# A change to a kernel

A Trainium2 kernel in raw Bass. Each change is traced through the code before it is run; then its result is given, and at the end why.

## The inputs

From the reference program:

~~~python
kernel_name = 'mk_xattn_ffn_d1_seqx_r8_81a49a'
~~~

The reference program's inputs, by name, type and shape:

~~~text
x: float32 [16, 128, 128]
ctx_1024: float32 [16, 120, 128]
L0_xattn_Wq: float32 [128, 128]
L0_xattn_bq: float32 [128]
L0_xattn_Wk: float32 [128, 128]
L0_xattn_bk: float32 [128]
L0_xattn_Wv: float32 [128, 128]
L0_xattn_bv: float32 [128]
L0_ffn_Wqkv: float32 [6, 128, 3072]
L0_ffn_q_scale: float32 [6, 64]
L0_ffn_k_scale: float32 [6, 64]
L0_ffn_Wo: float32 [6, 1024, 128]
L0_ffn_ln_g: float32 [6, 128]
L0_ffn_ln_b: float32 [6, 128]
L0_ffn_W1: float32 [6, 128, 682]
L0_ffn_b1: float32 [6, 682]
L0_ffn_W2: float32 [6, 341, 128]
L0_ffn_b2: float32 [6, 128]
~~~

## The kernel

This version passes the check below. Parts that the changes do not touch are left out, as marked.

~~~python
import numpy as np
import concourse.bass as bass
from concourse import mybir
from concourse.alu_op_type import AluOpType as ALU
F32 = mybir.dt.float32
BF16 = mybir.dt.bfloat16
F32R = mybir.dt.float32r
ACT = mybir.ActivationFunctionType
AX = mybir.AxisListType
P = 128
B = 16
CT = 120
L = 6
H = 16
E = 64
# ... lines 16 to 18 left out
FCH = 3
FC = 114
QUAD = 4
NQ = B // QUAD
UNITS = L * B
QUADS = L * NQ
# ... lines 25 to 29 left out
Q0, K0, Q1, K1, V0, V1 = range(6)
def head(g, k):
    return 8 * (g // 2) + 2 * k + g % 2
def constants():
    half = np.arange(0, E, 2, dtype=np.float32)
# ... lines 35 to 43 left out
    sign = np.where(np.arange(E) < E // 2, -1.0, 1.0).astype(np.float32)
# ... lines 45 to 50 left out
def build(nc, x_d, ctx_d, xw_d, xv_d, bv_d, wqkv_d, qk_scale_d, wo_d, w1_d, w2_d, vec_d, rope_d, const_d, out_d):
    def sb(name, shape, dt=F32):
        return nc.alloc_sbuf_tensor(name, shape, dt)
    x1 = sb("x1", [P, B, P])
    xr = sb("xr", [P, B, P])
    wqkv = sb("wqkv", [P, 3 * INNER])
    w_hi = sb("w_hi", [P, 3 * INNER], F32R)
    w_lo = sb("w_lo", [P, 3 * INNER], F32R)
    wo = sb("wo", [P, 8, P])
    w1 = sb("w1", [P, 2 * FCH, FC])
# ... lines 61 to 67 stand in the diff
    consts = sb("consts", [P, 2 * P])
    ident = consts[:, P:2 * P]
    ident16 = sb("ident16", [P, P], BF16)
    band16 = sb("band16", [P, 4, P], BF16)
# ... lines 72 to 95 left out
    mv = sb("mv", [P, 2, QUAD, 2])
    rstd = sb("rstd", [P, 2, QUAD])
    xsh = sb("xsh", [P, QUAD, P])
    xh = sb("xh", [P, QUAD, P])
# ... lines 100 to 106 stand in the diff
    bv = sb("bv", [1, P])
    ctx = sb("ctx", [CT, 2, QUAD, P])
    ctxT = sb("ctxT", [P, QUAD * CT])
    xq = sb("xq", [P, 2, QUAD * P])
# ... lines 111 to 129 stand in the diff
    rope_ready = sem("rope_ready")
    zeroed, exponent_ready = sem("zeroed"), sem("exponent_ready")
    w_hi_ready, w_ready = sems("w_hi_ready", 6), sems("w_ready", 6)
    xt_ps, xt_hi_ready, xt_ready = (sem(s) for s in ("xt_ps", "xt_hi_ready", "xt_ready"))
    qkv_ps = sems("qkv_ps", 6)
    sq_ready, ss_ready, rope_done, qk_added, tq_ps, tq_ready = (
        sems(s, 4) for s in ("sq_ready", "ss_ready", "rope_done", "qk_added", "tq_ps", "tq_ready"))
    ss_clamped, ln_done, rn_guess, rn_ready, k_ready, v_ready = (
        sems(s, 2) for s in ("ss_clamped", "ln_done", "rn_guess", "rn_ready", "k_ready", "v_ready"))
    s_ps, max_ready, bias_ready, rsum_ready = (sems(s, 2) for s in ("s_ps", "max_ready", "bias_ready", "rsum_ready"))
    exp_ready, pr_ready, pt_ps, pt_ready = (sems(s, 4) for s in ("exp_ready", "pr_ready", "pt_ps", "pt_ready"))
# ... lines 141 to 154 stand in the diff
        if live(s, lag):
            task(s - lag, *args)
    def due(s, lag, first=0, last=QUADS):
        return (s - lag) % QUAD == 0 and first <= (s - lag) // QUAD < last
    def run_quad(s, lag, task, *args):
        if due(s, lag):
            task((s - lag) // QUAD, *args)
    def run_input(s, lag, task):
        if due(s, lag, -NQ, QUADS - NQ):
            task((s - lag) // QUAD + NQ)
# ... lines 165 to 173 left out
    with block as block:
        @block.sync
        def _(sp):
# ... lines 177 to 182 left out
            for q in range(NQ):
                if q >= 2:
                    sp.wait_ge(c_tr_ps, 2 * (q - 2) + 2)
                sp.dma_start(ctx[:, q % 2], ctx_d[q * QUAD:(q + 1) * QUAD].rearrange("b t d -> t b d")).then_inc(ld_ctx[q % 2], 16)
                if q + 1 < NQ:
                    s = slice((q + 1) * QUAD, (q + 2) * QUAD)
                    sp.dma_start(x1[:, s, :], x_d[s].rearrange("b t d -> t b d")).then_inc(ld_x[q + 1], 16)
            def load_qkv(l):
                if l >= 1:
                    for c in range(6):
                        sp.wait_ge(w_ready[c], l)
                sp.dma_start(wqkv[:], wqkv_d[l]).then_inc(ld_qkv, 16)
            def load_scales(l):
                if l >= 1:
                    sp.wait_ge(rope_ready, 4 * l)
                sp.dma_start(qks[:], qk_scale_d[l].unsqueeze(0).broadcast_to([P, 2, E])).then_inc(ld_scale, 16)
            def load_wo(l):
                if l >= 1:
                    sp.wait_ge(y_ps, l * B)
                sp.dma_start(wo[:], wo_d[l]).then_inc(ld_wo, 16)
            def load_w1(l):
# ... lines 204 to 215 stand in the diff
                if f >= 1:
                    sp.wait_ge(f_xh, f)
# ... lines 218 to 243 stand in the diff
                sp.dma_start(out_d[s].rearrange("b t d -> t b d"), x1[:, s, :]).then_inc(stored, 16)
            sp.wait_ge(stored, 16 * NQ)
        @block.tensor
        def _(pe):
            mm, tr = nc.tensor.matmul, nc.tensor.transpose
            def cross_transpose(q):
                pe.wait_ge(c_xn, q + 1)
                for b in range(QUAD):
                    i = tr(ps[:, 0, b * P:(b + 1) * P], xh[:, b, :], ident)
# ... lines 253 to 257 left out
            def cross_project(q):
                pe.wait_ge(c_tr, 2 * q + 1)
                mm(ps[:, 2, :], xw[:, 0, :], xhT[:], start=True, stop=True).then_inc(c_qk_ps, 1)
                pe.wait_ge(c_tr, 2 * q + 2)
                mm(ps[:, 3, 0:QUAD * CT], xw[:, 1, :], ctxT[:], start=True, stop=True).then_inc(c_qk_ps, 1)
# ... lines 263 to 287 left out
            def bank_free(s, *users):
                for semaphore, lag in users:
                    if live(s, lag):
                        pe.wait_ge(semaphore, s - lag + 1)
                        return
            def bank_free_of_quad(s, semaphore, lag, per, before=0):
                if due(s, lag):
                    pe.wait_ge(semaphore, ((s - lag) // QUAD + 1) * per + before)
            def bank_free_of_input(s, lag):
                if due(s, lag, -NQ, QUADS - NQ):
                    pe.wait_ge(xt_ready, (s - lag) // QUAD + NQ + 1)
            def transpose_x(f):
                pe.wait_ge(x_final, f + 1)
                for b in range(QUAD):
                    i = tr(ps[:, X_BANK, b * P:(b + 1) * P], xr[:, f % NQ * QUAD + b, :], ident)
                i.then_inc(xt_ps, 1)
            def project(u, c):
                pe.wait_ge(xt_ready, u // QUAD + 1)
                if u % B == 0:
                    pe.wait_ge(w_ready[c], layer_of(u) + 1)
                w = slice(CHUNK_COLS[c], CHUNK_COLS[c] + 512)
                o = ps[:, QKV_BANK[c], :]
                mm(o, xt_hi[:, xslot(u), :], w_hi[:, w], start=True, stop=False)
                mm(o, xt_hi[:, xslot(u), :], w_lo[:, w], start=False, stop=False)
                mm(o, xt_lo[:, xslot(u), :], w_hi[:, w], start=False, stop=True).then_inc(qkv_ps[c], 1)
            def transpose_qk(u, c):
                pe.wait_ge(k_ready[c // 2] if c % 2 else qk_added[c], u + 1)
                for k in range(4):
                    i = tr(ps[:, TQ_BANK[c], k * P:(k + 1) * P], t1[:, c, k * P:(k + 1) * P], ident)
                i.then_inc(tq_ps[c], 1)
# ... lines 318 to 330 left out
            def transpose_p(u, g):
                pe.wait_ge(pr_ready[g], u + 1)
                for k in range(4):
                    i = tr(ps[:, TP_BANK[g], k * P:(k + 1) * P], pr[:, g, k, :], ident)
                i.then_inc(pt_ps[g], 1)
            def weigh_values(u, h2):
                pe.wait_ge(pt_ready[2 * h2], u + 1)
                pe.wait_ge(pt_ready[2 * h2 + 1], u + 1)
                pe.wait_ge(v_ready[h2], u + 1)
                for k in range(4):
                    for odd in range(2):
                        g = 2 * h2 + odd
                        h = head(g, k)
                        i = mm(ps[odd * E:odd * E + E, O_BANK[h2], k * P:(k + 1) * P], v[:, par(u), h * E:(h + 1) * E], pT[:, g, k, :],
                               start=True, stop=True)
                i.then_inc(o_ps[h2], 1)
            def output_projection(u):
                if u % B == 0:
                    pe.wait_ge(ld_wo, 16 * (layer_of(u) + 1))
                pe.wait_ge(o_ready[0], u + 1)
                pe.wait_ge(o_ready[1], u + 1)
                for c in range(8):
                    i = mm(ps[:, Y_BANK, 0:P], oT[:, par(u), c, :], wo[:, c, :], start=c == 0, stop=c == 7)
                i.then_inc(y_ps, 1)
            def ffn_transpose(f):
                pe.wait_ge(f_xh, f + 1)
# ... lines 357 to 375 stand in the diff
                    for c in range(FCH):
                        k = FC + 1 if c == 0 else FC
# ... lines 378 to 480 stand in the diff
            cross_project(0)
            for q in range(NQ):
                if q + 1 < NQ:
                    cross_transpose(q + 1)
# ... lines 485 to 488 left out
            pe.wait_ge(x_final, NQ)
            for s in range(FIRST_STEP, LAST_STEP):
                step(s)
        @block.scalar
        def _(act):
            A = nc.scalar.activation
            def cross_copy_inputs(q):
                act.wait_ge(c_tr_ps, 2 * q + 1)
                A(xhT[:], ps[:, 0, :], ACT.Copy).then_inc(c_tr, 1)
                act.wait_ge(c_tr_ps, 2 * q + 2)
                A(ctxT[:], ps[:, 1, 0:QUAD * CT], ACT.Copy).then_inc(c_tr, 1)
# ... lines 500 to 514 left out
            def copy_xt(f):
# ... lines 516 to 520 left out
            def square(u, c):
# ... lines 522 to 525 left out
            def upper_w(u, c):
# ... lines 527 to 532 left out
            def guess_norm(u, h2):
# ... lines 534 to 543 left out
            def copy_qk(u, c):
# ... lines 545 to 548 left out
            def exps(u, g):
# ... lines 550 to 554 left out
                for k in range(4):
                    h = 2 * k + odd
                    i = A(pr[:, g, k, :], ps[:, S_BANK[odd], k * P:(k + 1) * P], ACT.Exp, bias=nbias[:, h2, odd, k:k + 1],
                          scale=rn[:, par(u), h2, 0, h:h + 1], accum_out=psums[:, h2, odd, k:k + 1])
                i.then_inc(exp_ready[g], 1)
            def copy_pT(u, g):
# ... lines 561 to 563 left out
                A(pT[:, g].rearrange("p a q -> p (a q)"), ps[:, TP_BANK[g], :], ACT.Copy).then_inc(pt_ready[g], 1)
            def copy_o(u, h2):
                act.wait_ge(o_ps[h2], u + 1)
                A(oT[:, par(u), 4 * h2:4 * h2 + 4, :].rearrange("p a t -> p (a t)"), ps[:, O_BANK[h2], :], ACT.Copy).then_inc(o_ready[h2], 1)
            def ffn_upper(f):
                act.wait_ge(f_xhT, f + 1)
                A(xhT_hi[:], xhT[:], ACT.Copy).then_inc(f_hi, 1)
# ... lines 571 to 606 stand in the diff
            act.wait_ge(ld_const, 80)
            A(ident16[:], ident, ACT.Copy).then_inc(const_ready, 1)
            act.wait_ge(const_ready, 9)
            cross_copy_inputs(0)
# ... lines 611 to 619 left out
            for s in range(FIRST_STEP, LAST_STEP):
                step(s)
        @block.gpsimd
        def _(pool):
            G = nc.gpsimd
            G.memset(ones[:], 1.0).then_inc(const_ready, 1)
            G.memset(minus_half[:], -0.5).then_inc(exponent_ready, 1)
            G.memset(three_halves[:], 1.5).then_inc(const_ready, 1)
            G.memset(half_shift[:], 0.5 * float(np.log(LN_SHIFT))).then_inc(const_ready, 1)
            G.memset(xsh[0:1, :, E:P], 0.0).then_inc(const_ready, 1)
            def cross_power(n):
                pool.wait_ge(c_var, n + 1)
                G.tensor_scalar(rstd[:, n % 2, :], mv[:, n % 2, :, 1], EPS, None, ALU.add).then_inc(c_sum_eps, 1)
                pool.wait_ge(c_sum_eps, n + 1)
                G.tensor_tensor(rstd[:, n % 2, :], rstd[:, n % 2, :], minus_half[:], ALU.pow).then_inc(c_rstd, 1)
            def ffn_power(f):
                pool.wait_ge(f_var, f + 1)
# ... lines 637 to 646 stand in the diff
            def split_first_weights(c):
                w = slice(CHUNK_COLS[c], CHUNK_COLS[c] + 512)
                pool.wait_ge(ld_qkv, 16)
                G.tensor_copy(w_hi[:, w], wqkv[:, w]).then_inc(w_hi_ready[c], 1)
                pool.wait_ge(w_hi_ready[c], 1)
                G.tensor_tensor(w_lo[:, w], wqkv[:, w], w_hi[:, w], ALU.subtract).then_inc(w_ready[c], 1)
            def lower_w(u, c):
                if u % B == B - 1 and u + 1 < UNITS:
                    w = slice(CHUNK_COLS[c], CHUNK_COLS[c] + 512)
                    pool.wait_ge(w_hi_ready[c], layer_of(u) + 2)
                    G.tensor_tensor(w_lo[:, w], wqkv[:, w], w_hi[:, w], ALU.subtract).then_inc(w_ready[c], 1)
            def rotate(u, c):
                pool.wait_ge(rope_done[c], u + 1)
                G.tensor_tensor(t1[:, c, :], t1[:, c, :], t2[:, c, :], ALU.add).then_inc(qk_added[c], 1)
            def refine_norm(u, h2):
# ... lines 662 to 665 left out
                G.tensor_tensor(t, r, r, ALU.mult).then_inc(newton[h2], 1)
                pool.wait_ge(newton[h2], 3 * u + 1)
                G.tensor_tensor(t, t, s, ALU.mult).then_inc(newton[h2], 1)
                pool.wait_ge(newton[h2], 3 * u + 2)
                G.tensor_tensor(t, t, three_halves[:], ALU.add).then_inc(newton[h2], 1)
                pool.wait_ge(newton[h2], 3 * u + 3)
                G.tensor_tensor(r, r, t, ALU.mult).then_inc(rn_ready[h2], 1)
            def normalise_k(u, h2):
# ... lines 674 to 676 left out
                w = t1[:, c, :].rearrange("p (h e) -> p h e", h=8)
                G.tensor_tensor(w, w, rn[:, par(u), h2, 1, :].unsqueeze(2).broadcast_to([P, 8, E]), ALU.mult).then_inc(k_ready[h2], 1)
            def normalise_p(u, g):
                pool.wait_ge(rsum_ready[g // 2], u + 1)
# ... lines 681 to 702 stand in the diff
            pool.wait_ge(exponent_ready, 1)
            for n in range(2 * NQ):
                cross_power(n)
                if n in (3, 5, 6):
# ... lines 707 to 709 left out
            pool.wait_ge(const_ready, 9)
            for s in range(FIRST_STEP, LAST_STEP):
                step(s)
# ... lines 713 to 718 stand in the diff
            V.tensor_copy(xt_hi[E:P, :, 0:1], zeros[E:P, :].unsqueeze(2)).then_inc(const_ready, 1)
            V.tensor_copy(xt_lo[E:P, :, 0:1], zeros[E:P, :].unsqueeze(2)).then_inc(const_ready, 1)
            def aggregate(n):
                for b in range(QUAD):
                    i = V.bn_aggr(mv[:, n % 2, b, :], st[:, n % 2, b, :])
                return i
            def apply(dst, src, n):
                for b in range(QUAD):
                    i = V.tensor_scalar(dst(b), src(b), mv[:, n % 2, b, 0:1], rstd[:, n % 2, b:b + 1], ALU.subtract, ALU.mult)
                return i
            NORM_X, NORM_OUT = [0, 1, 2, 4], [3, 5, 6, 7]
            def cross_stats(src, n):
                for b in range(QUAD):
                    V.bn_stats(st[:, n % 2, b, :], src(b)).then_inc(c_stats, 1)
# ... lines 733 to 743 left out
            def cross_max(q):
# ... lines 745 to 748 left out
                V.tensor_scalar(nmax[:, 1, 0, :], nmax[:, 0, 0, :], float(P) ** -0.5, None, ALU.mult).then_inc(c_max, 1)
            def cross_normalise_p(q):
                dve.wait_ge(c_exp, 4 * q + 4)
                V.reciprocal(rsum[:, 0, 0, :], psums[:, 0, 0, :]).then_inc(c_sum, 1)
                dve.wait_ge(c_sum, q + 1)
                V.tensor_tensor(pr[:, 0, :, 0:CT], pr[:, 0, :, 0:CT], rsum[:, 0, 0, :].unsqueeze(2).broadcast_to([P, QUAD, CT]),
                                ALU.mult).then_inc(c_pn, 1)
            def cross_add(q):
                s = slice(q * QUAD, (q + 1) * QUAD)
                dve.wait_ge(c_o_ps, q + 1)
                V.tensor_tensor(x1[:, s, :], x1[:, s, :], ps[:, 7, :].rearrange("p (b d) -> p b d", b=QUAD), ALU.add).then_inc(c_x1, 1)
                dve.wait_ge(c_x1, q + 1)
                cross_stats(lambda b: x1[:, q * QUAD + b, :], NORM_OUT[q])
            def cross_normalise_out(q):
                n = NORM_OUT[q]
                dve.wait_ge(c_rstd, n + 1)
# ... lines 765 to 771 stand in the diff
                                    halves(qks[:, a, :])[:, ::-1, :], ALU.mult).then_inc(rope_ready, 1)
            def lower_xt(f):
                dve.wait_ge(xt_hi_ready, f + 1)
                s = slice(f % NQ * QUAD, f % NQ * QUAD + QUAD)
                x = ps[:, X_BANK, :].rearrange("p (b t) -> p b t", b=QUAD)
                V.tensor_tensor(xt_lo[0:E, s, :], x[0:E], xt_hi[0:E, s, :], ALU.subtract)
                V.tensor_tensor(xt_lo[E:P, s, 1:P], x[E:P, :, 0:P - 1], xt_hi[E:P, s, 1:P], ALU.subtract).then_inc(xt_ready, 1)
            def lower_w(u, c):
                if u % B == B - 1 and u + 1 < UNITS:
                    w = slice(CHUNK_COLS[c], CHUNK_COLS[c] + 512)
                    dve.wait_ge(w_hi_ready[c], layer_of(u) + 2)
                    V.tensor_tensor(w_lo[:, w], wqkv[:, w], w_hi[:, w], ALU.subtract).then_inc(w_ready[c], 1)
            def sum_squares(u, c):
# ... lines 785 to 787 left out
                V.tensor_reduce(ss[:, par(u), c // 2, c % 2, :], sq[:, c, :].rearrange("p (h e) -> p h e", h=8), AX.X,
                                ALU.add).then_inc(ss_ready[c], 1)
# ... lines 790 to 794 left out
            def rotary(u, c):
# ... lines 796 to 813 left out
            def copy_qk(u, c):
# ... lines 815 to 818 left out
            def row_max(u, h2):
# ... lines 820 to 825 left out
                V.tensor_tensor(nbias[:, h2], nmax[:, h2], rn[:, par(u), h2, 0, :].rearrange("p (k o) -> p o k", o=2),
                                ALU.mult).then_inc(bias_ready[h2], 1)
            def inverse_sum(u, h2):
                dve.wait_ge(exp_ready[2 * h2], u + 1)
                dve.wait_ge(exp_ready[2 * h2 + 1], u + 1)
                V.reciprocal(rsum[:, h2].rearrange("p o k -> p (o k)"),
                             psums[:, h2].rearrange("p o k -> p (o k)")).then_inc(rsum_ready[h2], 1)
            def copy_pT(u, g):
# ... lines 834 to 836 left out
                V.tensor_copy(pT[:, g].rearrange("p a q -> p (a q)"), ps[:, TP_BANK[g], :]).then_inc(pt_ready[g], 1)
            def copy_o(u, h2):
                dve.wait_ge(o_ps[h2], u + 1)
                V.tensor_copy(oT[:, par(u), 4 * h2:4 * h2 + 4, :].rearrange("p a t -> p (a t)"), ps[:, O_BANK[h2], :]).then_inc(o_ready[h2], 1)
            def add_residual(u):
                dve.wait_ge(y_ps, u + 1)
# ... lines 843 to 849 stand in the diff
                aggregate(f).then_inc(f_var, 1)
            def ffn_normalise(f):
# ... lines 852 to 913 stand in the diff
            cross_stats_x(0)
            cross_stats_x(1)
            cross_normalise_x(0)
            dve.wait_ge(ld_const, 80)
            V.tensor_copy(band16[:], consts[:, 0:P].unsqueeze(1).broadcast_to([P, 4, P])).then_inc(const_ready, 1)
# ... lines 919 to 933 left out
def kernel(**inputs):
# ... lines 935 to 941 left out
    w2 = np.zeros((L, FCH * FC, P), np.float32)
# ... lines 943 to 946 left out
    vec = np.zeros((L, P, 2 + 2 * FCH), np.float32)
# ... lines 948 to 968 left out
    args = [nc.dram_tensor(k, w.shape, F32, kind="ExternalInput").ap() for k, w in arrays.items()]
# ... lines 970 to 973 left out
~~~

## The check

Each version is built for the chip and then run in the instruction-level simulator with its race detector on. The run must end, and the outputs must be finite and agree with the reference within bounds. A version can fail by a data race, a semaphore race, a deadlock, NaN or inf, wrong values, a read of memory that it has not written, or a refusal by the build. The simulator fills memory that was never written with NaN and refuses most reads of bytes that still belong to an earlier tile.

## Change 1, to the kernel above

~~~diff
--- before.py
+++ after.py
@@ -61,7 +61,7 @@
     w1_hi = sb("w1_hi", [P, 2 * FCH, FC], F32R)
     w1_lo = sb("w1_lo", [P, 2 * FCH, FC], F32R)
     w2 = sb("w2", [FC + 1, FCH, P])
-    vec = sb("vec", [P, 2 + 2 * FCH])
+    vec = sb("vec", [P, L, 2 + 2 * FCH])
     qks = sb("qks", [P, 2, E])
     rope_base = sb("rope_base", [P, 4, E])
     rope = sb("rope", [P, 2, 4, E])
@@ -100,7 +100,7 @@
     xhT = sb("xhT", [P, QUAD * P])
     xhT_hi = sb("xhT_hi", [P, QUAD * P], F32R)
     xhT_lo = sb("xhT_lo", [P, QUAD * P], F32R)
-    gate = sb("gate", [FC, 2, QUAD * P])
+    gate = sb("gate", [FC, FCH, QUAD * P])
     hT = sb("hT", [FC + 1, FCH, QUAD * P])
     xw = sb("xw", [P, 3, P])
     xvec = sb("xvec", [P, 2])
@@ -111,19 +111,20 @@
     xk = sb("xk", [P, 2, QUAD * CT])
     xvv = sb("xvv", [CT, 2, QUAD, P])
     ps = nc.alloc_psum_tensor("ps", [P, 8, 512], F32)
-    QKV_BANK = [1, 0, 1, 0, 0, 0]
-    TQ_BANK = [4, 4, 5, 5]
-    TP_BANK = [5, 4, 4, 5]
-    O_BANK = [7, 7]
-    Y_BANK, D_BANK, X_BANK, XH_BANK = 7, 6, 6, 4
+    QKV_BANK = [1, 0, 1, 0, 0, 1]
+    TQ_BANK = [4, 4, 5, 4]
+    TP_BANK = [4, 5, 4, 5]
+    GATE_BANK = [1, 1, 0]
+    VALUE_BANK = [1, 0, 1]
+    O_BANK = [7, 6]
+    Y_BANK, D_BANK, X_BANK, XH_BANK = 7, 6, 6, 5
     S_BANK = [2, 3]
-    GATE_BANK, VALUE_BANK = 0, 1
     def sem(name):
         return nc.alloc_semaphore(name)
     def sems(name, n):
         return [sem(f"{name}{k}") for k in range(n)]
-    ld_const, ld_qkv, ld_scale, ld_wo, ld_w1, ld_ffn = (
-        sem(s) for s in ("ld_const", "ld_qkv", "ld_scale", "ld_wo", "ld_w1", "ld_ffn"))
+    ld_const, ld_qkv, ld_scale, ld_wo, ld_w1, ld_w2, ld_vec = (
+        sem(s) for s in ("ld_const", "ld_qkv", "ld_scale", "ld_wo", "ld_w1", "ld_w2", "ld_vec"))
     ld_x = [sem(f"ld_x{q}") for q in range(NQ)]
     ld_ctx = [sem(f"ld_ctx{q}") for q in range(2)]
     const_ready, x_final = sem("const_ready"), sem("x_final")
@@ -141,14 +142,14 @@
     o_ps, o_ready = sems("o_ps", 2), sems("o_ready", 2)
     y_ps, x_updated = sem("y_ps"), sem("x_updated")
     newton = sems("newton", 2)
-    f_shifted, f_stats, f_var, f_sum, f_rstd, f_xh, f_xhT_ps, f_xhT, f_h_ps, f_gate, f_h, f_y_ps = (
-        sem("f_" + s) for s in ("shifted", "stats", "var", "sum", "rstd", "xh", "xhT_ps", "xhT", "h_ps", "gate", "h", "y_ps"))
+    f_shifted, f_half, f_stats, f_var, f_sum, f_rstd, f_xh, f_xhT_ps, f_xhT, f_g_ps, f_v_ps, f_gate, f_h, f_y_ps = (
+        sem("f_" + s) for s in ("shifted", "half", "stats", "var", "sum", "rstd", "xh", "xhT_ps", "xhT", "g_ps", "v_ps", "gate", "h", "y_ps"))
     c_stats, c_var, c_sum_eps, c_rstd, c_xn, c_tr_ps, c_tr, c_qk_ps, c_qk, c_s_ps, c_max, c_exp, c_sum, c_pn, c_pT_ps, c_pT, c_o_ps, c_x1 = (
         sem("c_" + s) for s in ("stats", "var", "sum_eps", "rstd", "xn", "tr_ps", "tr", "qk_ps", "qk", "s_ps", "max", "exp", "sum", "pn",
                                 "pT_ps", "pT", "o_ps", "x1"))
     f_hi, f_lo, w1_hi_ready, w1_ready = sem("f_hi"), sem("f_lo"), sem("w1_hi_ready"), sem("w1_ready")
     final_sum, stored = sem("final_sum"), sem("stored")
-    FIRST_STEP, LAST_STEP = -4, 108
+    FIRST_STEP, LAST_STEP = -7, 102
     def live(s, lag):
         return 0 <= s - lag < UNITS
     def run(s, lag, task, *args):
@@ -204,12 +205,10 @@
                 if l >= 1:
                     sp.wait_ge(w1_ready, l)
                 sp.dma_start(w1[:], w1_d[l]).then_inc(ld_w1, 16)
-            def load_rest(l):
+            def load_w2(l):
                 if l >= 1:
                     sp.wait_ge(f_y_ps, l * NQ)
-                    sp.wait_ge(f_h, l * NQ * FCH)
-                sp.dma_start(w2[:], w2_d[l]).then_inc(ld_ffn, 16)
-                sp.dma_start(vec[:], vec_d[l]).then_inc(ld_ffn, 16)
+                sp.dma_start(w2[:], w2_d[l]).then_inc(ld_w2, 16)
             def shift_tokens(f):
                 s = slice(f % NQ * QUAD, f % NQ * QUAD + QUAD)
                 sp.wait_ge(x_updated, f * QUAD + QUAD)
@@ -218,26 +217,26 @@
                 else:
                     sp.wait_ge(const_ready, 9)
                 sp.dma_start(xsh[1:P, :, E:P], xr[0:P - 1, s, E:P]).then_inc(f_shifted, 16)
-                sp.dma_start(xsh[:, :, 0:E], xr[:, s, 0:E]).then_inc(f_shifted, 16)
             load_qkv(0)
             load_scales(0)
             load_wo(0)
             load_w1(0)
-            load_rest(0)
+            load_w2(0)
+            sp.dma_start(vec[:], vec_d.rearrange("l p v -> p l v")).then_inc(ld_vec, 16)
             for l in range(L):
+                if l + 1 < L:
+                    load_scales(l + 1)
+                shift_tokens(NQ * l)
                 if l >= 1:
-                    load_rest(l)
+                    load_w2(l)
+                shift_tokens(NQ * l + 1)
                 if l + 1 < L:
                     load_qkv(l + 1)
-                    load_scales(l + 1)
-                shift_tokens(NQ * l)
-                shift_tokens(NQ * l + 1)
-                if l + 1 < L:
                     load_w1(l + 1)
                 shift_tokens(NQ * l + 2)
+                shift_tokens(NQ * l + 3)
                 if l + 1 < L:
                     load_wo(l + 1)
-                shift_tokens(NQ * l + 3)
             for q in range(NQ):
                 sp.wait_ge(final_sum, q + 1)
                 s = slice(q * QUAD, (q + 1) * QUAD)
@@ -357,19 +356,25 @@
                 for b in range(QUAD):
                     i = tr(ps[:, XH_BANK, b * P:(b + 1) * P], xh[:, b, :], ident)
                 i.then_inc(f_xhT_ps, 1)
-            def ffn_up(f, c):
-                if f % NQ == 0 and c == 0:
+            def ffn_up_gate(f, c):
+                if f % NQ == 0:
                     pe.wait_ge(w1_ready, f // NQ + 1)
-                if c == 0:
-                    pe.wait_ge(f_lo, f + 1)
-                for o, cc in ((ps[0:FC, GATE_BANK, :], FCH + c), (ps[0:FC, VALUE_BANK, :], c)):
-                    mm(o, w1_hi[:, cc, :], xhT_hi[:], start=True, stop=False)
-                    mm(o, w1_lo[:, cc, :], xhT_hi[:], start=False, stop=False)
-                    i = mm(o, w1_hi[:, cc, :], xhT_lo[:], start=False, stop=True)
-                i.then_inc(f_h_ps, 1)
+                pe.wait_ge(f_lo, f + 1)
+                o = ps[0:FC, GATE_BANK[c], :]
+                mm(o, w1_hi[:, FCH + c, :], xhT_hi[:], start=True, stop=False)
+                mm(o, w1_lo[:, FCH + c, :], xhT_hi[:], start=False, stop=False)
+                mm(o, w1_hi[:, FCH + c, :], xhT_lo[:], start=False, stop=True).then_inc(f_g_ps, 1)
+            def ffn_up_value(f, c):
+                if f % NQ == 0:
+                    pe.wait_ge(w1_ready, f // NQ + 1)
+                pe.wait_ge(f_lo, f + 1)
+                o = ps[0:FC, VALUE_BANK[c], :]
+                mm(o, w1_hi[:, c, :], xhT_hi[:], start=True, stop=False)
+                mm(o, w1_lo[:, c, :], xhT_hi[:], start=False, stop=False)
+                mm(o, w1_hi[:, c, :], xhT_lo[:], start=False, stop=True).then_inc(f_v_ps, 1)
             def ffn_down(f):
                 if f % NQ == 0:
-                    pe.wait_ge(ld_ffn, 32 * (f // NQ + 1))
+                    pe.wait_ge(ld_w2, 16 * (f // NQ + 1))
                 pe.wait_ge(f_h, (f + 1) * FCH)
                 for b in range(QUAD):
                     o = ps[:, D_BANK, b * P:(b + 1) * P]
@@ -378,103 +383,115 @@
                         i = mm(o, hT[0:k, c, b * P:(b + 1) * P], w2[0:k, c, :], start=c == 0, stop=c == FCH - 1)
                 i.then_inc(f_y_ps, 1)
             def step(s):
+                if live(s, 3):
+                    bank_free(s, (o_ready[0], 3))
+                    output_projection(s - 3)
+                if live(s, 1):
+                    bank_free(s, (pt_ready[2], 3), (tq_ready[K1], 2))
+                    transpose_qk(s - 1, Q0)
+                if live(s, 2):
+                    bank_free(s, (pt_ready[3], 3), (tq_ready[Q1], 2))
+                    transpose_p(s - 2, 1)
+                if live(s, 1):
+                    bank_free(s, (rope_done[K1], 1))
+                    project(s - 1, V0)
+                if due(s, 8):
+                    bank_free(s, (pt_ready[1], 2), (pt_ready[3], 3), (pt_ready[3], 4), (pt_ready[3], 5))
+                    ffn_transpose((s - 8) // QUAD)
                 if live(s, 1):
                     bank_free(s, (tq_ready[Q0], 1))
-                    bank_free_of_quad(s, f_xhT, 7, 1)
                     transpose_qk(s - 1, K0)
                 if live(s, 0):
-                    bank_free(s, (rope_done[Q1], 1))
-                    bank_free_of_quad(s, f_h, 8, FCH, -1)
+                    bank_free(s, (v_ready[1], 2), (rope_done[Q1], 1))
                     project(s - 0, Q0)
-                if live(s, 1):
-                    bank_free(s, (v_ready[1], 2), (rope_done[K1], 1))
-                    bank_free_of_quad(s, f_h, 8, FCH, -1)
-                    project(s - 1, V0)
+                if live(s, 0):
+                    bank_free(s, (v_ready[0], 1))
+                    project(s - 0, K0)
                 if live(s, 1):
                     bank_free(s, (exp_ready[2], 2))
                     bank_free(s, (exp_ready[3], 2))
                     scores(s - 1, 0)
-                if live(s, 0):
-                    bank_free(s, (v_ready[0], 1))
-                    project(s - 0, K0)
-                if live(s, 1):
-                    bank_free(s, (pt_ready[0], 2))
-                    transpose_qk(s - 1, Q1)
+                if due(s, 8):
+                    bank_free(s, (rope_done[Q0], 0), (v_ready[1], 2), (v_ready[1], 3), (v_ready[1], 4), (v_ready[1], 5))
+                    ffn_up_gate((s - 8) // QUAD, 0)
+                if due(s, 8):
+                    bank_free(s, (rope_done[Q0], 0), (v_ready[1], 2), (v_ready[1], 3), (v_ready[1], 4), (v_ready[1], 5))
+                    bank_free_of_quad(s, f_gate, 8, FCH, -2)
+                    ffn_up_gate((s - 8) // QUAD, 1)
                 if live(s, 2):
                     bank_free(s, (tq_ready[K0], 1), (pt_ready[2], 3))
-                    transpose_p(s - 2, 1)
-                if live(s, 3):
-                    bank_free(s, (o_ready[1], 3))
-                    output_projection(s - 3)
+                    transpose_p(s - 2, 0)
+                if live(s, 1):
+                    bank_free(s, (pt_ready[1], 2))
+                    bank_free_of_quad(s, f_xhT, 8, 1)
+                    transpose_qk(s - 1, Q1)
+                if live(s, 0):
+                    bank_free(s, (rope_done[Q0], 0))
+                    bank_free_of_quad(s, f_gate, 8, FCH, -1)
+                    bank_free_of_quad(s, f_gate, 8, FCH, -2)
+                    project(s - 0, Q1)
+                if live(s, 1):
+                    bank_free(s, (pt_ready[0], 2), (tq_ready[K0], 1))
+                    transpose_qk(s - 1, K1)
                 if due(s, 8):
-                    bank_free(s, (rope_done[K0], 0), (v_ready[0], 1), (v_ready[1], 2), (v_ready[1], 3), (v_ready[1], 4), (v_ready[1], 5))
-                    bank_free_of_quad(s, f_h, 8, FCH, -1)
-                    bank_free_of_quad(s, f_h, 8, FCH, -2)
-                    bank_free(s, (rope_done[Q0], 0), (rope_done[Q1], 1), (rope_done[Q1], 2), (rope_done[Q1], 3), (rope_done[Q1], 4), (rope_done[Q1], 5))
-                    bank_free_of_quad(s, f_h, 12, FCH)
-                    ffn_up((s - 8) // QUAD, 2)
-                if live(s, 1):
-                    bank_free(s, (tq_ready[Q1], 1))
-                    transpose_qk(s - 1, K1)
-                if due(s, 7):
-                    bank_free(s, (rope_done[K0], 0), (v_ready[0], 1), (v_ready[1], 2), (v_ready[1], 3), (v_ready[1], 4))
-                    bank_free(s, (rope_done[Q0], 0), (rope_done[Q1], 1), (rope_done[Q1], 2), (rope_done[Q1], 3), (rope_done[Q1], 4))
-                    bank_free_of_quad(s, f_h, 11, FCH)
-                    bank_free_of_quad(s, f_h, 11, FCH, -1)
-                    ffn_up((s - 7) // QUAD, 0)
-                if live(s, 2):
-                    bank_free(s, (pt_ready[1], 2), (tq_ready[K0], 1))
-                    transpose_p(s - 2, 2)
+                    bank_free(s, (rope_done[K0], 0), (v_ready[0], 1), (v_ready[0], 2), (v_ready[0], 3), (v_ready[0], 4), (v_ready[0], 5))
+                    bank_free_of_quad(s, f_h, 12, FCH, -1)
+                    bank_free_of_quad(s, f_gate, 12, FCH)
+                    ffn_up_gate((s - 8) // QUAD, 2)
+                if due(s, 9, -NQ, QUADS - NQ):
+                    bank_free(s, (o_ready[1], 3), (o_ready[1], 4), (o_ready[1], 5), (o_ready[1], 6))
+                    bank_free_of_quad(s, x_final, 9, 1, NQ)
+                    transpose_x((s - 9) // QUAD + NQ)
+                if due(s, 8):
+                    bank_free(s, (rope_done[Q1], 0), (v_ready[1], 2), (v_ready[1], 3), (v_ready[1], 4), (v_ready[1], 5))
+                    bank_free_of_quad(s, f_gate, 8, FCH, -1)
+                    bank_free_of_quad(s, f_gate, 8, FCH, -2)
+                    ffn_up_value((s - 8) // QUAD, 0)
                 if live(s, 2):
                     bank_free(s, (x_updated, 3))
                     weigh_values(s - 2, 0)
+                if due(s, 8):
+                    bank_free(s, (rope_done[K0], 0), (v_ready[0], 1), (v_ready[0], 2), (v_ready[0], 3), (v_ready[0], 4), (v_ready[0], 5))
+                    bank_free_of_quad(s, f_gate, 8, FCH)
+                    bank_free_of_quad(s, f_h, 12, FCH, -1)
+                    ffn_up_value((s - 8) // QUAD, 1)
+                if live(s, 2):
+                    bank_free(s, (tq_ready[Q1], 1), (pt_ready[1], 2))
+                    bank_free_of_quad(s, f_xhT, 8, 1)
+                    transpose_p(s - 2, 3)
+                if live(s, 2):
+                    bank_free(s, (tq_ready[K1], 1), (pt_ready[0], 2))
+                    transpose_p(s - 2, 2)
+                if due(s, 8):
+                    bank_free(s, (rope_done[Q1], 0), (v_ready[1], 2), (v_ready[1], 3), (v_ready[1], 4), (v_ready[1], 5))
+                    bank_free_of_quad(s, f_h, 8, FCH, -2)
+                    bank_free_of_quad(s, f_gate, 8, FCH, -1)
+                    bank_free_of_quad(s, f_gate, 8, FCH, -2)
+                    ffn_up_value((s - 8) // QUAD, 2)
+                if live(s, 0):
+                    bank_free(s, (rope_done[K0], 0))
+                    bank_free_of_quad(s, f_h, 8, FCH, -1)
+                    bank_free_of_quad(s, f_gate, 8, FCH)
+                    project(s - 0, K1)
+                if live(s, 2):
+                    bank_free(s, (o_ready[1], 3))
+                    bank_free_of_input(s, 9)
+                    bank_free_of_quad(s, x_final, 9, 1, NQ)
+                    weigh_values(s - 2, 1)
                 if live(s, 1):
                     bank_free(s, (exp_ready[0], 1))
                     bank_free(s, (exp_ready[1], 1))
                     scores(s - 1, 1)
-                if live(s, 0):
-                    bank_free(s, (rope_done[K0], 0))
-                    bank_free_of_quad(s, f_h, 7, FCH, -2)
+                if live(s, 1):
+                    bank_free(s, (rope_done[Q1], 0), (v_ready[1], 2))
                     bank_free_of_quad(s, f_h, 8, FCH)
-                    project(s - 0, K1)
-                if live(s, 0):
-                    bank_free(s, (rope_done[Q0], 0))
-                    bank_free_of_quad(s, f_h, 7, FCH, -2)
-                    bank_free_of_quad(s, f_h, 8, FCH)
-                    project(s - 0, Q1)
-                if live(s, 2):
-                    bank_free(s, (tq_ready[K1], 1), (pt_ready[0], 2))
-                    transpose_p(s - 2, 3)
-                if live(s, 0):
-                    bank_free(s, (pt_ready[2], 2), (tq_ready[K0], 1))
-                    transpose_qk(s - 0, Q0)
-                if due(s, 12, -NQ, QUADS - NQ):
-                    bank_free_of_quad(s, x_final, 12, 1, NQ)
-                    bank_free_of_input(s, 16)
-                    transpose_x((s - 12) // QUAD + NQ)
-                if due(s, 10):
-                    bank_free_of_input(s, 14)
-                    bank_free_of_quad(s, x_final, 14, 1, NQ)
-                    ffn_down((s - 10) // QUAD)
-                if live(s, 1):
-                    bank_free(s, (pt_ready[3], 2), (tq_ready[K1], 1))
-                    transpose_p(s - 1, 0)
-                if due(s, 6):
-                    bank_free(s, (tq_ready[Q0], 0), (pt_ready[2], 2), (pt_ready[2], 3))
-                    ffn_transpose((s - 6) // QUAD)
-                if live(s, 1):
-                    bank_free(s, (rope_done[K1], 0), (v_ready[0], 1))
+                    bank_free_of_quad(s, f_h, 8, FCH, -2)
+                    bank_free_of_quad(s, f_gate, 8, FCH, -1)
+                    bank_free_of_quad(s, f_gate, 8, FCH, -2)
                     project(s - 1, V1)
-                if due(s, 7):
-                    bank_free(s, (v_ready[1], 1), (rope_done[K1], 0), (v_ready[1], 2), (v_ready[1], 3), (v_ready[1], 4))
-                    bank_free_of_quad(s, f_h, 7, FCH, -2)
-                    bank_free(s, (rope_done[Q1], 0), (rope_done[Q1], 1), (rope_done[Q1], 2), (rope_done[Q1], 3), (rope_done[Q1], 4))
-                    bank_free_of_quad(s, f_h, 11, FCH)
-                    bank_free_of_quad(s, f_h, 11, FCH, -1)
-                    ffn_up((s - 7) // QUAD, 1)
-                if live(s, 2):
-                    bank_free(s, (o_ready[0], 2))
-                    weigh_values(s - 2, 1)
+                if due(s, 8):
+                    bank_free(s, (o_ready[1], 2), (o_ready[1], 3), (o_ready[1], 4), (o_ready[1], 5))
+                    ffn_down((s - 8) // QUAD)
             pe.wait_ge(ld_const, 80)
             pe.wait_ge(const_ready, 9)
             cross_transpose(0)
@@ -571,36 +588,38 @@
             def ffn_gate(f, c):
                 if c == 0:
                     nc.scalar.preload_act_table(ACT.Gelu)
-                j = f * FCH + c
-                act.wait_ge(f_h_ps, j + 1)
-                A(gate[:, j % 2, :], ps[0:FC, GATE_BANK, :], ACT.Gelu, bias=vec[0:FC, 2 + FCH + c:3 + FCH + c]).then_inc(f_gate, 1)
+                act.wait_ge(f_g_ps, f * FCH + c + 1)
+                if f >= 1:
+                    act.wait_ge(f_h, (f - 1) * FCH + c + 1)
+                A(gate[:, c, :], ps[0:FC, GATE_BANK[c], :], ACT.Gelu, bias=vec[0:FC, f // NQ, 2 + FCH + c:3 + FCH + c]).then_inc(f_gate, 1)
                 if c == FCH - 1:
                     nc.scalar.preload_act_table_set("natural_log_exp_and_others")
             def step(s):
-                run_quad(s, 8, ffn_gate, 1)
-                run_quad(s, 7, ffn_upper)
+                run(s, 1, guess_norm, 1)
+                run(s, 2, copy_pT, 1)
+                run(s, 2, exps, 2)
+                run(s, 1, copy_qk, K0)
+                run(s, 1, upper_w, V0)
+                run_quad(s, 8, ffn_upper)
                 run(s, 0, square, Q0)
                 run(s, 0, upper_w, Q0)
-                run(s, 2, copy_pT, 0)
-                run(s, 1, guess_norm, 1)
-                run(s, 1, upper_w, V0)
                 run(s, 0, square, K0)
                 run(s, 0, upper_w, K0)
+                run_quad(s, 8, ffn_gate, 0)
+                run_quad(s, 8, ffn_gate, 1)
+                run(s, 2, copy_pT, 0)
                 run(s, 1, copy_qk, Q1)
+                run(s, 1, exps, 0)
+                run(s, 0, square, Q1)
+                run(s, 0, upper_w, Q1)
+                run_quad(s, 8, ffn_gate, 2)
+                run_input(s, 9, copy_xt)
                 run(s, 1, exps, 1)
-                run(s, 1, exps, 0)
-                run_input(s, 13, copy_xt)
-                run_quad(s, 8, ffn_gate, 2)
-                run_quad(s, 7, ffn_gate, 0)
-                run(s, 2, copy_pT, 2)
+                run(s, 2, copy_pT, 3)
                 run(s, 0, guess_norm, 0)
+                run(s, 2, copy_o, 0)
                 run(s, 0, square, K1)
                 run(s, 0, upper_w, K1)
-                run(s, 0, square, Q1)
-                run(s, 0, upper_w, Q1)
-                run(s, 2, copy_pT, 3)
-                run(s, 0, copy_qk, Q0)
-                run(s, 1, exps, 2)
                 run(s, 1, copy_v, 1)
                 run(s, 1, upper_w, V1)
                 run(s, 1, exps, 3)
@@ -637,10 +656,17 @@
                 G.tensor_scalar(rstd[:, f % 2, :], mv[:, f % 2, :, 1], EPS, None, ALU.add).then_inc(f_sum, 1)
                 pool.wait_ge(f_sum, f + 1)
                 G.tensor_tensor(rstd[:, f % 2, :], rstd[:, f % 2, :], minus_half[:], ALU.pow).then_inc(f_rstd, 1)
+            def copy_half(f):
+                s = slice(f % NQ * QUAD, f % NQ * QUAD + QUAD)
+                pool.wait_ge(x_updated, f * QUAD + QUAD)
+                if f >= 1:
+                    pool.wait_ge(f_xh, f)
+                G.tensor_copy(xsh[:, :, 0:E], xr[:, s, 0:E]).then_inc(f_half, 1)
             def split_w1(l):
                 pool.wait_ge(ld_w1, 16 * (l + 1))
                 if l >= 1:
-                    pool.wait_ge(f_h_ps, l * NQ * FCH)
+                    pool.wait_ge(f_g_ps, l * NQ * FCH)
+                    pool.wait_ge(f_v_ps, l * NQ * FCH)
                 G.tensor_copy(w1_hi[:], w1[:]).then_inc(w1_hi_ready, 1)
                 pool.wait_ge(w1_hi_ready, l + 1)
                 G.tensor_tensor(w1_lo[:], w1[:], w1_hi[:], ALU.subtract).then_inc(w1_ready, 1)
@@ -681,22 +707,23 @@
                 w = pr[:, g]
                 G.tensor_tensor(w, w, rsum[:, g // 2, g % 2, :].unsqueeze(2).broadcast_to([P, 4, P]), ALU.mult).then_inc(pr_ready[g], 1)
             def step(s):
+                run(s, 1, refine_norm, 0)
+                run(s, 2, normalise_p, 1)
+                run(s, 1, normalise_k, 0)
+                run(s, 1, refine_norm, 1)
+                run(s, 2, lower_w, V1)
+                run_quad(s, 7, ffn_power)
+                run(s, 2, normalise_p, 3)
+                run_quad(s, 6, copy_half)
+                run(s, 1, rotate, K1)
+                run(s, 1, lower_w, K1)
+                run(s, 1, normalise_k, 1)
+                run(s, 0, rotate, Q0)
+                run(s, 2, normalise_p, 2)
+                run(s, 0, rotate, Q1)
                 run(s, 0, rotate, K0)
                 run(s, 0, lower_w, K0)
-                run(s, 2, normalise_p, 3)
-                run(s, 0, rotate, Q0)
-                run_quad(s, 6, ffn_power)
                 run(s, 1, normalise_p, 0)
-                run(s, 0, refine_norm, 0)
-                run(s, 1, normalise_p, 1)
-                run(s, 0, normalise_k, 0)
-                run(s, 0, rotate, K1)
-                run(s, 0, lower_w, K1)
-                run(s, 0, rotate, Q1)
-                run(s, 1, lower_w, V1)
-                run(s, 0, refine_norm, 1)
-                run(s, 0, normalise_k, 1)
-                run(s, 1, normalise_p, 2)
                 for l in range(L):
                     if at(s, 5, l):
                         split_w1(l)
@@ -713,6 +740,8 @@
         @block.vector
         def _(dve):
             V = nc.vector
+            def halves(t):
+                return t.rearrange("p (a e) -> p a e", a=2)
             V.memset(zeros[:], 0.0).then_inc(zeroed, 1)
             V.memset(hT[96:FC + 1, 0, :], 1.0).then_inc(const_ready, 1)
             dve.wait_ge(zeroed, 1)
@@ -765,7 +794,6 @@
                 apply(lambda b: xr[:, q * QUAD + b, :], lambda b: x1[:, q * QUAD + b, :], n).then_inc(x_final, 1)
             def rope_tables(l):
                 dve.wait_ge(ld_scale, 16 * l + 16)
-                halves = lambda t: t.rearrange("p (a e) -> p a e", a=2)
                 for a in range(2):
                     V.tensor_tensor(rope[:, l % 2, 2 * a, :], rope_base[:, 2 * a, :], qks[:, a, :], ALU.mult).then_inc(rope_ready, 1)
                     V.tensor_tensor(halves(rope[:, l % 2, 2 * a + 1, :]), halves(rope_base[:, 2 * a + 1, :]),
@@ -843,7 +871,8 @@
                 x = xr[:, xslot(u), :]
                 V.tensor_tensor(x, x, ps[:, Y_BANK, 0:P], ALU.add).then_inc(x_updated, 1)
             def ffn_stats(f):
-                dve.wait_ge(f_shifted, 32 * (f + 1))
+                dve.wait_ge(f_shifted, 16 * (f + 1))
+                dve.wait_ge(f_half, f + 1)
                 for b in range(QUAD):
                     V.bn_stats(st[:, f % 2, b, :], xsh[:, b, :]).then_inc(f_stats, 1)
                 dve.wait_ge(f_stats, 4 * (f + 1))
@@ -852,62 +881,66 @@
                 dve.wait_ge(f_rstd, f + 1)
                 if f >= 1:
                     dve.wait_ge(f_xhT_ps, f)
-                apply(lambda b: xh[:, b, :], lambda b: xsh[:, b, :], f).then_inc(f_xh, 1)
+                for b in range(QUAD):
+                    i = V.scalar_tensor_tensor(out=xh[:, b, :], in0=xsh[:, b, :], scalar=mv[:, f % 2, b, 0:1],
+                                               in1=rstd[:, f % 2, b:b + 1].broadcast_to([P, P]),
+                                               op0=ALU.subtract, op1=ALU.mult)
+                i.then_inc(f_xh, 1)
             def ffn_affine(f):
-                if f % NQ == 0:
-                    dve.wait_ge(ld_ffn, 32 * (f // NQ + 1))
+                if f == 0:
+                    dve.wait_ge(ld_vec, 16)
+                l = f // NQ
                 dve.wait_ge(f_xhT_ps, f + 1)
-                V.tensor_scalar(xhT[:], ps[:, XH_BANK, :], vec[:, 0:1], vec[:, 1:2], ALU.mult, ALU.add).then_inc(f_xhT, 1)
+                V.tensor_scalar(xhT[:], ps[:, XH_BANK, :], vec[:, l, 0:1], vec[:, l, 1:2], ALU.mult, ALU.add).then_inc(f_xhT, 1)
             def ffn_lower(f):
                 dve.wait_ge(f_hi, f + 1)
                 V.tensor_tensor(xhT_lo[:], xhT[:], xhT_hi[:], ALU.subtract).then_inc(f_lo, 1)
             def ffn_gated(f, c):
-                j = f * FCH + c
-                dve.wait_ge(f_gate, j + 1)
-                V.scalar_tensor_tensor(out=hT[0:FC, c, :], in0=ps[0:FC, VALUE_BANK, :], scalar=vec[0:FC, 2 + c:3 + c],
-                                       in1=gate[:, j % 2, :], op0=ALU.add, op1=ALU.mult).then_inc(f_h, 1)
+                dve.wait_ge(f_gate, f * FCH + c + 1)
+                dve.wait_ge(f_v_ps, f * FCH + c + 1)
+                V.scalar_tensor_tensor(out=hT[0:FC, c, :], in0=ps[0:FC, VALUE_BANK[c], :], scalar=vec[0:FC, f // NQ, 2 + c:3 + c],
+                                       in1=gate[:, c, :], op0=ALU.add, op1=ALU.mult).then_inc(f_h, 1)
             def ffn_residual(f):
                 s = slice(f % NQ * QUAD, f % NQ * QUAD + QUAD)
                 dve.wait_ge(f_y_ps, f + 1)
-                V.tensor_tensor(xr[:, s, :], xr[:, s, :], ps[:, D_BANK, :].rearrange("p (b d) -> p b d", b=QUAD),
-                                ALU.add).then_inc(x_final, 1)
+                x = xr[:, s, :]
+                V.tensor_tensor(x, x, ps[:, D_BANK, :].rearrange("p (b d) -> p b d", b=QUAD), ALU.add).then_inc(x_final, 1)
                 if f >= QUADS - NQ:
                     dve.wait_ge(x_final, NQ + f + 1)
-                    V.tensor_tensor(x1[:, s, :], x1[:, s, :], xr[:, s, :], ALU.add).then_inc(final_sum, 1)
+                    V.tensor_tensor(x1[:, s, :], x1[:, s, :], x, ALU.add).then_inc(final_sum, 1)
             def step(s):
-                run_input(s, 15, lower_xt)
-                run_quad(s, 7, ffn_stats)
+                run_quad(s, 8, ffn_normalise)
+                run(s, 1, sum_squares, K1)
                 run(s, 2, row_max, 1)
                 run(s, 1, rotary, K1)
-                run(s, 3, copy_o, 0)
-                run_quad(s, 7, ffn_normalise)
-                run(s, 1, rotary, Q1)
-                run(s, 1, lower_w, Q1)
-                run_quad(s, 7, ffn_affine)
-                run(s, 1, sum_squares, Q1)
-                run(s, 1, sum_squares, K1)
-                run_quad(s, 8, ffn_gated, 1)
-                run(s, 1, copy_qk, K0)
-                run(s, 3, copy_o, 1)
                 run(s, 1, clamp_norm, 1)
+                run(s, 1, copy_qk, Q0)
+                run_quad(s, 7, ffn_stats)
                 run(s, 1, copy_v, 0)
+                run_quad(s, 8, ffn_affine)
+                run_quad(s, 9, ffn_residual)
+                run(s, 3, add_residual)
+                run(s, 2, inverse_sum, 1)
+                run(s, 1, lower_w, V0)
+                run_quad(s, 8, ffn_lower)
                 run(s, 0, rotary, Q0)
                 run(s, 0, lower_w, Q0)
                 run(s, 1, row_max, 0)
-                run_quad(s, 7, ffn_lower)
-                run(s, 2, inverse_sum, 1)
+                run(s, 0, sum_squares, K0)
                 run(s, 0, rotary, K0)
-                run(s, 2, copy_pT, 1)
-                run(s, 1, lower_w, V0)
-                run(s, 3, add_residual)
-                run(s, 0, sum_squares, K0)
                 run(s, 1, copy_qk, K1)
+                run(s, 0, rotary, Q1)
+                run(s, 0, lower_w, Q1)
+                run_quad(s, 8, ffn_gated, 0)
+                run(s, 2, copy_pT, 2)
+                run_input(s, 9, lower_xt)
                 run(s, 0, sum_squares, Q0)
-                run_quad(s, 11, ffn_residual)
+                run_quad(s, 8, ffn_gated, 1)
                 run(s, 0, clamp_norm, 0)
+                run_quad(s, 8, ffn_gated, 2)
                 run(s, 1, inverse_sum, 0)
-                run_quad(s, 7, ffn_gated, 0)
-                run_quad(s, 8, ffn_gated, 2)
+                run(s, 0, sum_squares, Q1)
+                run(s, 2, copy_o, 1)
                 for l in range(1, L):
                     if at(s, -8, l):
                         rope_tables(l)
~~~

### Trace

1. Hunks in order.
 - `vec` becomes [P, L, 8] and `gate` becomes [FC, FCH, 512].
 - Bank tables change: QKV, TQ, TP, GATE, VALUE, O=[7,6], XH=5. D and X stay at 6.
 - `ld_ffn` splits into `ld_w2`/`ld_vec`. `f_h_ps` splits into `f_g_ps`/`f_v_ps`. `f_half` is new. Steps now run from -7 to 101.
 - SP: `load_w2`, one `vec` load, half of the shift DMA gone, loads reordered.
 - PE: `ffn_up` splits into gate and value parts, and `step` is rewritten.
 - ACT: `ffn_gate` changes and `step` is reordered.
 - Pool: `copy_half` is added, `split_w1` changes and `step` is reordered.
 - DVE: `halves` moves, `ffn_stats`, `ffn_normalise`, `ffn_affine` and `ffn_gated` change, and `step` is reordered.

2. `vec` readers. The load is `vec_d.rearrange("l p v -> p l v")` into [P, 6, 8], and the shapes agree. DVE waits `ld_vec` 16 at f == 0. ACT's `ffn_gate` has no such wait. Its `f_g_ps` comes from a matmul behind `f_lo`, which follows `f_hi`, then `f_xhT`, then the `ffn_affine` that did wait. Closed. Growth is 160 B for `vec` and 2048 B for `gate`.

3. `xsh`. Its second half comes from the DMA with `f_shifted` (16 per f), its first half from Pool's `tensor_copy` with `f_half`. `ffn_stats` waits for 16(f+1) and f+1. Both writers wait for `f_xh` f before overwriting. Closed.

4. `ffn_normalise` uses `scalar_tensor_tensor` with SBUF `xsh`, a [P,1] scalar from `mv` and a zero-step broadcast of `rstd`. All start at partition 0, so the two-quadrant hazard in the Trainium skill's VectorE page does not arise. `f_rstd` orders `mv` and `rstd`. Closed.

5. Bank 0 at a quad step such as s=8: V0(7), K0(8), G2, VALUE1, K1(8). The waits are `rope_done[K1]` lag 1, `v_ready[0]` lag 1, `rope_done[K0]` lag 0, `f_gate` 3, and `f_h` 2. Each names the reader of the previous occupant.

6. Bank 1 at s=8: Q0(8), G0, G1, Q1(8), VALUE0, VALUE2, V1(7). The waits are `v_ready[1]` lag 2, `rope_done[Q0]` lag 0, `f_gate` 1, `f_gate` 2, `rope_done[Q1]` lag 0, `f_h` 1, and `f_h` 3. At s=100 the fallbacks `v_ready[..]` lag 5 name unit 95, the last. Closed.

7. Bank 4: Q0, K0, TP0, K1, TP2 wait `pt_ready[2]` lag 3, `tq_ready[Q0]`, `tq_ready[K0]`, `pt_ready[0]`, `tq_ready[K1]`. Bank 5: TP1, XH, Q1, TP3 wait `pt_ready[3]` lag 3, `pt_ready[1]` lag 2, `f_xhT`, `tq_ready[Q1]`. Closed.

8. Bank 7: `output_projection(s-3)` follows `o_ready[0]` of s-3, and `weigh_values(s-2, 0)` follows `x_updated` of s-3. Closed.

9. Bank 6 in a middle trip, s=9. Step 8 ended with `ffn_down(0)`. `transpose_x(4)` waits `x_final` (0+1)+4 = 5, which is `ffn_residual(0)`, and `o_ready[1]` for unit 6. Then `weigh_values(7, 1)` waits `xt_ready` (9-9)//4+4+1 = 5. Steady state closes.

10. Bank 6 in the first trips. `due(s, 9, -NQ, QUADS - NQ)` holds at s = -7, -3, 1, 5, giving `transpose_x` of f = 0, 1, 2, 3. All four write `ps[:, X_BANK, ...]`, bank 6. What keeps `transpose_x(1)` at s=-3 from overwriting f=0 before ACT's `copy_xt(0)` and DVE's `lower_xt(0)` have read it?
 - `bank_free(s, (o_ready[1], 3), ... (o_ready[1], 6))` needs `live(-3, lag)`, that is 0 <= -3-lag. It is false for all four lags, so no wait is emitted.
 - `bank_free_of_quad(s, x_final, 9, 1, NQ)` needs `due(-3, 9)` with first=0. The quotient is -12/4 = -3, so no wait is emitted.
 - `transpose_x(1)` itself waits `x_final` >= 2. PE has already passed `pe.wait_ge(x_final, NQ)`, which is 4.
 - Other PE work from s=-7 to s=-3: every `live` lag is nonnegative, so s-lag is negative and nothing is issued. Every quad task has first=0 and is silent too.
 
 PE therefore issues four transposes into bank 6 for f=0 and four more for f=1 with no wait on a reader between them.

11. Does the reader side order it? `lower_xt(0)` waits `xt_hi_ready` 1, and its first operand is `x = ps[:, X_BANK, :]`. Its only report is `xt_ready`, which PE waits on in `project` (first at s=0) and in `bank_free_of_input`. That helper at lag 9 stands only before `weigh_values(s - 2, 1)`, which is not live before s=2. ACT and DVE cannot hold PE back through anything else before s=-3.

12. The old step had `bank_free_of_input(s, 16)` before `transpose_x` at lag 12. For f=1 at old s=0 it gave (0-16)//4+4+1 = 1, exactly the read of f=0. The new block lists `o_ready[1]` and `x_final` only, so the corresponding wait at lag 13 went with the rewrite. In steady state intervening users of the bank cover it. In the prologue there are none.

13. Later prologue trips. At s=1 the step before ran `project(0, ...)`, which waits `xt_ready` 1 only, so `transpose_x(2)` lacks a direct wait for the read of f=1 too. At s=2 `weigh_values(0, 1)` waits `pt_ready[2]`, made by DVE after `lower_xt(2)` on its queue, so that one closes.

14. Could the chip tolerate it? The PSUM page of the Trainium skill says the hardware neither arbitrates nor stalls a TensorE write against a ScalarE or VectorE access of the same bank and quadrant, and that a semaphore must guard it. Here the bytes are the same as well: columns 0-511 of bank 6.

15. Hang check at s=8. PE's G1 needs `ffn_gate(0,0)`, which ACT reaches after Q0 and K0 squares, both projected earlier. VALUE2 needs `ffn_gated(0,0)`, after `rotary Q1`. V1 needs `ffn_gated(0,2)`, after VALUE2. `exps(7,3)` at the end of ACT's step needs `row_max(7,1)` in DVE's step 9, preceded there only by `sum_squares(8,K1)`, whose square ACT has already issued. No cycle is found.

16. SP: `load_w2(l)` waits `f_y_ps` 4l, reached at step 16l+4. `load_wo(l+1)` waits for `y_ps` at step 16l+18, just before its use at 16l+19. The rope load and `split_w1` also fit. At the end, lag 9 for f=23 is s=101, inside the range.

17. Ranking. The only fault found is in the prologue: `transpose_x(1)` writes bank 6 unordered against ACT and DVE reads of f=0, before any unit is projected. It exists on every schedule, since no ordering path joins the two. Wrong values might follow, but the unordered access comes first, and the race detector should report it. The forecast is a data race on PSUM bank 6.

Verdict before the run: it fails with a data race (chance of passing: 4 in 100).

### Result

The version failed with a data race.

~~~text
PsumBankConflict: PSUM bank conflict (core 0): Activation READ(ps) and the earlier PE WRITE(ps) both use PSUM bank 6, partitions 0-31, and nothing orders them: the earlier instruction is PE instruction #128 and engine Activation is only synchronized with PE instructions through #124.
Prior Instruction I-401 :  PE Matmult out=[dt.float32@ps_set+3456:[[4096, 128], [1, 128]]] in=[dt.float32@consts_set+128:[[256, 128], [1, 128]], dt.float32@xr_set+896:[[2048, 128], [1, 128]]] start_tensor_calc=True stop_tensor_calc=True is_transpose=True tile_size=(128, 128) tile_position=(0, 0)  update:S[xt_ps]++1
Current Instruction I-15947 : ACT Activation wait:S[xt_ps]>=1 out=[dt.float32r@xt_hi_set:[[2048, 64], [1, 512]]] in=[dt.float32@ps_set+3072:[[4096, 64], [1, 512]], 0, 1, 0] func=ActivationFunctionType.Copy 
~~~

## Trying a fix

Step 10 found it. PE #128 (I-401, from `xr_set+896`, slot 7) is the last transpose of `transpose_x(1)`; I-15947 is `copy_xt(0)` at `xt_ps` 1, synchronized through #124. The missing `xt_ready` wait at lag 13 must come before each `transpose_x`, which also covers step 13's s=1.

~~~diff
--- before.py
+++ after.py
@@ -442,4 +442,5 @@
                     bank_free(s, (o_ready[1], 3), (o_ready[1], 4), (o_ready[1], 5), (o_ready[1], 6))
                     bank_free_of_quad(s, x_final, 9, 1, NQ)
+                    bank_free_of_input(s, 13)
                     transpose_x((s - 9) // QUAD + NQ)
                 if due(s, 8):
~~~

At s=-3, 1 and 5 the new wait asks `xt_ready` for 1, 2 and 3, so both readers of the preceding input are done; at s=-7 it is silent. Those reads belong to DVE and ACT steps four earlier, so no cycle appears. No memory or semaphore is added. The remaining risk is a second ordering fault in the rewritten schedules, hidden by this early stop; the bank walks in steps 5 to 9 make that less likely. Chance of passing: 88 in 100.

The patched version passed the check.

The run confirms that the added `xt_ready` wait cures the race and that the hang check of step 15 holds in the simulator; the patched version was not run on a chip. The whole rewrite stays. The text above the patch says that the wait "must come before each `transpose_x`": only s=-3 needs it. At s=1 the `rope_done[Q0]` wait already orders the reads of f=1, so the wait there and later is redundant. No overlap is given up that other waits allowed.

## Why change 1 failed

The deciding rule is in the message and the Trainium skill's PSUM page: two engines on one bank and quadrant need ordering. In the starting kernel the `xt_ready` wait of `project(0, Q0)`, earlier in the same step, already supplied it; `bank_free_of_input(s, 16)` before `transpose_x` asked for the same value. That page says the chip does not arbitrate and colliding readers mostly get wrong data; f = 1 can also overwrite bytes not yet read, so a chip can be harmed.

The trace in hindsight. Steps 10 and 12 decided it and hold: the first found no emitted wait on a reader of bank 6 at s = -3, the second named the lost wait at its new lag 13, which is the one the patch adds.

Step 13 leaves f = 2 open after noting no direct wait. The schedule closes it: at s = 0 `project(0, Q1)` waits `rope_done[Q0]` 1, raised by DVE's `rotary(0, Q0)`, whose lines are left out, after `lower_xt(1)` on its in-order queue. The patched version adds a direct wait there, `xt_ready` 2.

The hang check of step 15 leans on left-out waits in `exps` and `row_max`. The failing run settled nothing there; the patched version ran to its end.

To carry over. When a pipelined schedule is rewritten, evaluate each bank-reuse wait at the first trips with real step numbers: if all its lagged users are not yet live, no wait is emitted, and a task that writes the same bank again needs a wait, direct or through another task's wait, that puts it behind its own previous reader.
